# A change to a kernel

A Trainium2 kernel in raw Bass. Each change is traced through the code before it is run; then its result is given, and at the end why.

## The inputs

From the reference program:

~~~python
kernel_name = 'mk_adaln_d1_jaxref_r4_9f3fa3'
~~~

The reference program's inputs, by name, type and shape:

~~~text
L0_attn_x: float32 [1, 4096, 256]
L0_attn_mem: float32 [64, 256]
L0_attn_wq: float32 [256, 256]
L0_attn_wk: float32 [256, 256]
L0_attn_wv: float32 [256, 256]
L0_attn_wo: float32 [256, 256]
L0_attn_w1: float32 [1024, 256]
L0_attn_b1: float32 [1024]
L0_attn_w2: float32 [256, 1024]
L0_attn_b2: float32 [256]
L0_attn_lin1: float32 [256, 256]
L0_attn_lin2: float32 [256, 256]
L0_attn_alpha: float32 []
L0_attn_theta: float32 []
L0_ffn_wg: float32 [64, 256]
L0_ffn_shared_w1: float32 [1536, 256]
L0_ffn_shared_w2: float32 [256, 768]
L0_ffn_expert_w1: float32 [64, 1536, 256]
L0_ffn_expert_w2: float32 [64, 256, 768]
L0_c: float32 [1, 256]
L0_wmod: float32 [256, 1536]
~~~

## The kernel

This version passes the check below. Parts that the changes do not touch are left out, as marked.

~~~python
import math
from contextlib import ExitStack
import concourse.bass as bass
from concourse import mybir
F32 = mybir.dt.float32
F32R = mybir.dt.float32r
BF16 = mybir.dt.bfloat16
I32 = mybir.dt.int32
U32 = mybir.dt.uint32
ALU = mybir.AluOpType
ACT = mybir.ActivationFunctionType
AX = mybir.AxisListType.X
P = 128
D = 256
DC = D // P
HID = 1024
# ... lines 17 to 20 left out
TOKENS = 4096
TILES = TOKENS // P
CH = 512
TPC = CH // P
CHUNKS = TOKENS // CH
E = 64
# ... lines 27 to 42 left out
def wait_past(engine, sem, value):
    if isinstance(value, int) and value <= 0:
        return
    engine.wait_ge(sem, value)
def wait_apart(engine, sem, value, passed):
    engine.wait_ge(sem, value)
    engine.sem_inc(passed, 1)
def flat(a):
    names = "abcd"[:len(a.shape) - 1]
    return a.rearrange(f"p {' '.join(names)} -> p ({' '.join(names)})")
def mm_split(nc, out, w, x, first, last):
    pairs = ((w[0], x[0]), (w[0], x[1]), (w[1], x[0]))
    for i, (a, b) in enumerate(pairs):
        ins = nc.tensor.matmul(out, a, b, start=first and i == 0, stop=last and i == 2, skip_group_check=True)
    return ins
# ... lines 58 to 69 left out
def inverse_sqrt(dve, done, calls, y, var, t, part=range(RSQRT_OPS)):
# ... lines 71 to 82 left out
LINE = 256
SHIFT = 192
UNIT = 32
ROW_BYTES = -(-ROW * 4 // UNIT) * UNIT
def to_line(nc, where, name, used):
    over = used % LINE
    if over:
        where.enter_context(nc.sbuf_tensor(name, [P, (LINE - over) // 4], F32))
def shared_buffers(nc, ctx, inner):
    def sb(where, name, shape, dt=F32):
        return where.enter_context(nc.sbuf_tensor(name, shape, dt))
# ... lines 94 to 103 left out
        "b2c": sb(inner, "b2c", [P, DC]),
# ... lines 105 to 108 left out
def cut(pair, *at):
    return tuple(t[at] for t in pair)
def memory_stage(nc, T, buf, psum, S):
    with ExitStack() as ctx:
        def sb(name, shape, dt=F32):
            return ctx.enter_context(nc.sbuf_tensor("a_" + name, shape, dt))
        def split(name, shape):
            return sb(name + "_high", shape, F32R), sb(name + "_low", shape, F32R)
        w1T, w2T, mod, ident, b1c, b2c = (buf[k] for k in ("w1T", "w2T", "mod", "ident", "b1c", "b2c"))
# ... lines 118 to 145 left out
        om, dz, zb, sg = (buf["early"][:, p * HID:(p + 1) * HID] for p in range(4))
# ... lines 147 to 161 left out
        swaT = sb("swaT", [P, DC, P])
# ... lines 163 to 169 left out
        with ExitStack() as at_first:
            raw = [at_first.enter_context(nc.sbuf_tensor(f"a_raw{i}", [P, HID], F32))[:] for i in range(8)]
# ... lines 172 to 180 left out
        def bank(b, n=CH):
            return psum[b][:, 0:n]
# ... lines 183 to 185 left out
        def mm(out, lhsT, rhs, first, last):
            return nc.tensor.matmul(out, lhsT, rhs, start=first, stop=last, skip_group_check=True)
# ... lines 188 to 196 left out
        CLEARED = E // (TILES // 2)
# ... lines 198 to 203 left out
        def _(sp):
# ... lines 205 to 240 left out
            def keep_swaT(n):
                if known(n, 1):
                    sp.wait_ge(S("swaT"), n + 1)
                    sp.dma_start(T["swaT"][bass.ds((n - 1) * P, P), :], flat(swaT[:])).then_inc(S("swaT_out"), 16)
            def clear_slots(i):
                part = bass.ds(i * CLEARED, CLEARED)
# ... lines 247 to 283 left out
        def _(pool):
# ... lines 285 to 329 left out
            def body(n, q, pairs):
# ... lines 331 to 346 left out
                pool.wait_ge(S("om"), n + 1)
                pool.wait_ge(S("h"), n + 1)
                pool.tensor_tensor(om[:], h[:], om[:], ALU.mult).then_inc(S("h_om"), 1)
                pool.wait_ge(S("h_om"), n + 1)
                wait_past(pool, S("dz"), 2 * n)
                pool.tensor_tensor(gp[:], om[:], sg[:], ALU.add).then_inc(S("gp"), 1)
# ... lines 353 to 364 left out
        def _(act):
            act.wait_ge(S("cond_in"), 16)
            act.activation(cond_s[:], cond[:], ACT.Sigmoid).then_inc(S("cond_s"), 1)
            def weight_high(name, raw, high):
                act.wait_ge(S(name), 16)
                act.copy(high, raw).then_inc(S("w_high"), 1)
            def turned(n):
# ... lines 372 to 374 left out
                act.copy(flat(xT[:]), bank(6, D)).then_inc(S("xT"), 1)
                wait_past(act, S("z_mm"), 2 * n)
                act.copy(flat(xTs[0][:]), bank(6, D)).then_inc(S("xT_high"), 1)
            def normalise(n, p, loads):
                act.wait_ge(S(f"x_in{p}"), loads * 16)
                m = n - 1
                act.activation(psum[6][:, D:2 * D], x_in[p][:], ACT.Identity, scale=rstd[:, bass.ds(m, 1)],
                               bias=offset[:, bass.ds(m, 1)]).then_inc(S("xn"), 1)
            def error_high(m, pm):
                act.wait_ge(S("e"), m + 1)
                wait_past(act, S("dW_mm"), 4 * m - 4 - 4 * pm)
                act.copy(es[pm][0][:], e[:]).then_inc(S("e_high"), 1)
                act.wait_ge(S("eT_mm"), m + 1)
                wait_past(act, S("dh_mm"), 2 * m)
                act.copy(flat(eT[0][:]), bank(2, D)).then_inc(S("eT_high"), 1)
                wait_past(act, S("swaT_out"), (m - 1) * 16)
                act.copy(flat(swaT[:]), psum[2][:, D:2 * D]).then_inc(S("swaT"), 1)
# ... lines 392 to 407 left out
            def body(n, q, pairs):
# ... lines 409 to 420 left out
                if known(n, 1):
                    act.wait_ge(S("v_mm"), n + 1)
                    wait_past(act, S("o_mm"), n)
                    act.copy(v[:, p, :], bank(1, D)).then_inc(S("v"), 1)
# ... lines 425 to 427 left out
                act.copy(xms[q][0][:], xm[:]).then_inc(S("xm_high"), 1)
# ... lines 429 to 437 left out
                if not known(n, 1):
                    act.wait_ge(S("v_mm"), n + 1)
                    act.copy(v[:, p, :], bank(1, D)).then_inc(S("v"), 1)
# ... lines 441 to 443 left out
                act.activation(om[:], zb[:], ACT.Sigmoid, scale=-1.0).then_inc(S("om"), 1)
# ... lines 445 to 453 left out
                act.copy(flat(probT[:, 2:4, :, :]), bank(2)).then_inc(S("probT_hi"), 1)
                for g in range(2):
                    act.wait_ge(S("hT_mm"), 2 * n + g + 1)
                    wait_past(act, S("pred_mm"), n)
                    act.copy(flat(hT[0][:, 4 * g:4 * g + 4, :]), bank(3 + g)).then_inc(S("hT_high"), 1)
# ... lines 459 to 468 left out
                act.copy(hsp[p][0][:], h[:]).then_inc(S("h_high"), 1)
# ... lines 470 to 480 left out
                act.copy(swa[:], psum[7][:, D:2 * D]).then_inc(S("swa"), 1)
# ... lines 482 to 488 left out
            act.copy(flat(hT[0][:]), first_xT(buf)).then_inc(S("xT_first_high"), 1)
            dz_high(LAST, 0)
            for j in range(4):
                act.wait_ge(S("dW"), 4 * (LAST - 1) + j + 1)
                k, part = j // 2, slice((j % 2) * CH, (j % 2 + 1) * CH)
                act.copy(w1T[0][:, k, part], dW1T[:, k, part]).then_inc(S("w_high"), 1)
            for g in range(4):
                act.wait_ge(S("w2T_mm"), g + 1)
                act.copy(flat(w2T[0][:, 2 * g:2 * g + 2, :]), bank(W2T_AT[g])).then_inc(S("w_high"), 1)
            act.wait_ge(S("w_high"), 14)
        @block.vector
        def _(dve):
            def weight_low(i, raw, pair):
                dve.wait_ge(S("w_high"), i)
                dve.tensor_tensor(pair[1], raw, pair[0].bitcast(F32), ALU.subtract).then_inc(S("w_low"), 1)
# ... lines 504 to 542 left out
            def error_low(m, pm):
# ... lines 544 to 548 left out
                dve.wait_ge(S("swaT"), m + 1)
# ... lines 550 to 566 left out
            def gather_dW(b, into, banks, js=range(4)):
                for j in js:
                    part = into[:, j // 2, (j % 2) * CH:(j % 2 + 1) * CH]
                    dve.wait_ge(S("dW_mm"), 4 * b + j + 1)
                    wait_past(dve, S("dW"), 4 * b + j - 7)
                    dve.tensor_tensor(part, part, bank(banks[j]), ALU.add).then_inc(S("dW"), 1)
# ... lines 573 to 575 left out
            def body(n, q, pairs):
# ... lines 577 to 581 left out
                dve.tensor_tensor(kT[1][:, :, p, :], psum[0][:, D:2 * D].rearrange("p (c t) -> p c t", c=DC),
                                  kT[0][:, :, p, :].bitcast(F32), ALU.subtract).then_inc(S("qk"), 1)
# ... lines 584 to 604 left out
                for g in range(2):
                    dve.wait_ge(S("z_mm"), 2 * n + g + 1)
                    wait_past(dve, S("h"), n)
                    wait_past(dve, S("om"), n)
# ... lines 609 to 694 left out
            def w1_low(j):
                k, part = j // 2, slice((j % 2) * CH, (j % 2 + 1) * CH)
# ... lines 697 to 710 left out
        def _(pe):
# ... lines 712 to 735 left out
            def backward(m):
# ... lines 737 to 739 left out
                for g in range(2):
                    for k in range(DC):
                        ins = mm_split(nc, bank((7, 0)[g]), cut(eT, slice(None), k, slice(None)),
                                       cut(w2n, slice(None), k, slice(g * CH, (g + 1) * CH)), k == 0, k == DC - 1)
                    ins.then_inc(S("dh_mm"), 1)
            def gradient_w2(b, tiles, banks):
                pe.wait_ge(S("e_low"), b + len(tiles))
                pe.wait_ge(S("h_low"), b + len(tiles))
                for j in range(4):
                    yield j
                    for t in tiles:
                        ins = mm_split(nc, bank(banks[j]),
                                       cut(es[t], slice(None), slice((j // 2) * P, (j // 2 + 1) * P)),
                                       cut(hsp[t], slice(None), slice((j % 2) * CH, (j % 2 + 1) * CH)),
                                       t == tiles[0], t == tiles[-1])
                    ins.then_inc(S("dW_mm"), 1)
            def gradient_w1(b, tiles, banks):
                pe.wait_ge(S("xm_low"), b - 1 + len(tiles))
                pe.wait_ge(S("dz_low"), 2 * (b - 1 + len(tiles)))
                for j in range(4):
                    yield j
                    for t, at in enumerate(tiles):
                        ins = mm_split(nc, bank(banks[j]),
                                       cut(xms[at], slice(None), slice((j // 2) * P, (j // 2 + 1) * P)),
                                       cut(dzs[t], slice(None), slice((j % 2) * CH, (j % 2 + 1) * CH)),
                                       t == 0, at == tiles[-1])
                    ins.then_inc(S("dW_mm"), 1)
            def gradient(n, q):
                if q % 2 == 0:
                    part = gradient_w2(n - 2, (0, 1), (1, 2, 3, 4))
                else:
                    part = gradient_w1(n - 2, ((q + 1) % 4, (q + 2) % 4), (1, 2, 3, 4))
                for j in part:
# ... lines 773 to 778 left out
            def values(n):
# ... lines 780 to 783 left out
                for k in range(DC):
                    ins = mm_split(nc, bank(1, D), cut(xTs, slice(None), k, slice(None)),
                                   cut(wv, slice(None), k, slice(None)), k == 0, k == DC - 1)
                ins.then_inc(S("v_mm"), 1)
            def hidden_layer(n, g, ks):
                for k in ks:
                    ins = mm_split(nc, bank(5 + g), cut(xTs, slice(None), k, slice(None)),
                                   cut(w1T, slice(None), k, slice(g * CH, (g + 1) * CH)), k == 0, k == DC - 1)
                if ks[-1] == DC - 1:
                    ins.then_inc(S("z_mm"), 1)
            def body(n, q, pairs):
# ... lines 795 to 799 left out
                for j in range(4):
                    for k in range(DC):
                        ins = mm(psum[0][:, j * P:(j + 1) * P], wqk[:, j // 2, k, (j % 2) * P:(j % 2 + 1) * P],
# ... lines 803 to 813 left out
                for c in range(DC):
                    for i, (left, right) in enumerate(((0, 0), (0, 1), (1, 0))):
                        for b in range(2):
                            rows = slice(b * DH, (b + 1) * DH)
                            ins = mm(psum[3 + b][:, c * D:(c + 1) * D], qT[left][rows, c, :], kT[right][rows, c, :, :],
# ... lines 819 to 860 left out
                for c in range(DC):
                    for t in range(2):
                        for b in range(2):
                            hd = 2 * c + b
                            ins = mm(psum[5][b * DH:(b + 1) * DH, c * P:(c + 1) * P],
# ... lines 866 to 870 left out
                for k in range(HC):
# ... lines 872 to 875 left out
                    ins = mm_split(nc, bank(7, D), cut(hT, slice(None), k, slice(None)),
                                   cut(w2T, slice(None), k, slice(None)), k == 0, k == HC - 1)
# ... lines 878 to 881 left out
                for k in range(DC):
                    ins = mm(psum[7][:, D:2 * D], oT[:, k, :], woT[:, k, :], k == 0, k == DC - 1)
# ... lines 884 to 886 left out
            def last_w1(at, t, first, last):
                for j in range(4):
                    ins = mm_split(nc, bank(3 + j),
                                   cut(xms[at], slice(None), slice((j // 2) * P, (j // 2 + 1) * P)),
                                   cut(dzs[t], slice(None), slice((j % 2) * CH, (j % 2 + 1) * CH)), first, last)
# ... lines 892 to 919 left out
            for g in range(4):
                for j in (2 * g, 2 * g + 1):
                    ins = mm_split(nc, psum[W2T_AT[g]][:, (j % 2) * D:(j % 2 + 1) * D],
                                   cut(hsp[0], slice(None), slice(j * P, (j + 1) * P)),
                                   cut(es[0], slice(None), slice(None)), False, j % 2 == 1)
# ... lines 925 to 928 left out
            for j in range(HC):
                mm(psum[3][:, j:j + 1], dz_sum[:, j * P:(j + 1) * P], ones[:, 0:1], True, True)
            for j in range(DC):
                ins = mm(psum[3][:, HC + j:HC + j + 1], e_sum[:, j * P:(j + 1) * P], ones[:, 0:1], True, True)
            ins.then_inc(S("db_mm"), 1)
def token_stage(nc, ctx, T, buf, psum, S):
    def sb(name, shape, dt=F32):
        return ctx.enter_context(nc.sbuf_tensor("b_" + name, shape, dt))
# ... lines 937 to 943 stand in the diff
    s2T = split("s2T", [P, FC, D])
    to_line(nc, ctx, "b_shift_2", 2 * SHIFT - SHIFT)
    h2 = split("h2", [P, HC, CH])
    to_line(nc, ctx, "b_line", SHIFT)
    before = sb("before", [P, P], BF16)
    every = sb("every", [P, P], BF16)
    slot_base = sb("slot_base", [P, E])
    carry = sb("carry", [P, E])
    xT = sb("xT", [P, TPC, D])
# ... lines 953 to 964 stand in the diff
    gate = sb("gate", [P, TPC, E])
    rest = sb("rest", [P, TPC, E])
# ... lines 967 to 973 stand in the diff
    moments = sb("moments", [P, TPC, 2])
    rstd = sb("rstd", [P, TPC])
    half = sb("half", [P, TPC])
    lmax = sb("lmax", [P, TPC])
    gsum = sb("gsum", [P, TPC])
    grec = sb("grec", [P, TPC])
    top = sb("top", [P, TPC, TOPK])
    wsum = sb("wsum", [P, TPC])
    wrec = sb("wrec", [P, TPC])
# ... lines 983 to 988 stand in the diff
        return nc.tensor.matmul(out, lhsT, rhs, start=first, stop=last, skip_group_check=True)
    def wide(a, n):
        return a.unsqueeze(2).to_broadcast([P, TPC, n])
    def rows_of(a):
        return a.unsqueeze(1).to_broadcast([P, TPC, D])
    def block_of(a, k):
        return a[:, :, k * P:(k + 1) * P]
    def by_tile(a):
        return a.rearrange("p (t n) -> p t n", t=TPC)
    gT, sil, gTs = hidden, [hidden[:, FC + p, :] for p in range(2)], h2
    x2_last, hm_last = xT, swaT
    s1_flat = [flat(t[:]) for t in s1T]
    s1_raw, at = [], 0
    for t in (row[0], buf["last_row"], hT):
        n = min(math.prod(t.shape[1:]), DC * 2 * FFN - at)
        s1_raw.append((slice(at, at + n), flat(t[:])[:, 0:n]))
        at += n
    s2_raw = hidden[:, 0:FC // 2, :].rearrange("p j n -> p (j n)")
    base = g2
    x_rows = T["x"].rearrange("(c t p) d -> p (c t) d", p=P, t=TPC)
    xT_tiles = T["xT"].rearrange("(c t p) d -> p (c t) d", p=P, t=TPC)
    swaT_tiles = T["swaT"].rearrange("(c t p) d -> p (c t) d", p=P, t=TPC)
# ... lines 1011 to 1013 left out
    LIN2_BANK, LIN2_FIRST = (7, 0), (7, 2)
# ... lines 1015 to 1022 left out
    def sync(sp, first_weights):
# ... lines 1024 to 1028 left out
        def load_swaT(c):
            wait_past(sp, S("parts"), c)
            sp.dma_start(swaT[:], swaT_tiles[:, tiles(c), :]).then_inc(S("swaT_in"), 16)
        def load(c):
            wait_past(sp, S("x2"), c)
            sp.dma_start(x[:], x_rows[:, tiles(c), :]).then_inc(S("x_in"), 16)
# ... lines 1035 to 1044 stand in the diff
        sp.wait_ge(S("h2_low"), 4)
        sp.dma_start(s2_raw, T["s2T"].rearrange("p k n -> p (k n)")).then_inc(S("s2_in"), 16)
        load_xT(2)
        load_swaT(1)
        load(1)
        with sp.Fori(1, CHUNKS - 2) as c:
            load_xT(c + 2)
            load_swaT(c + 1)
            store(c)
            load(c + 1)
        load_swaT(CHUNKS - 1)
# ... lines 1056 to 1059 left out
    def gpsimd(pool):
# ... lines 1061 to 1069 left out
        def tokens(c, row, p=None):
            if p is not None and (not isinstance(c, int) or c > 2):
                wait_apart(pool, S(f"row_out{p}"), sent(c, p), S("passed_pool"))
            pool.tensor_copy(row[:, :, D + E:ROW].bitcast(I32), token[:].unsqueeze(2)).then_inc(S("row_id"), 1)
# ... lines 1074 to 1080 stand in the diff
            if at:
                wait_apart(pool, S(at[0]), at[1], S("passed_pool"))
        def scatter(c, row, index, ks, done, step=None):
            wait_apart(pool, S("weight"), c, S("passed_pool"))
            wait_apart(pool, S("row_x"), c, S("passed_pool"))
            wait_apart(pool, S("index"), c, S("passed_pool"))
            for k in ks:
                if step:
# ... lines 1089 to 1098 stand in the diff
            routed_chunk(c, 1, pace)
            routed_chunk(c + 1, 0, pace)
        def pace_last(c, k):
            at = (None, ("sh_mm", (c - 1) * 2 * FC + 5), ("sh_mm", (c - 1) * 2 * FC + 10), ("gate_mm", c + 1),
# ... lines 1103 to 1113 left out
    def scalar(act):
        def turned_rows(c, banks):
            for g in range(2):
                act.wait_ge(S("hT_mm"), 2 * c - 1 + g)
                act.copy(hT[:, :, g * D:(g + 1) * D],
                         bank(banks[g]).rearrange("p (k t) -> p k t", k=DC)).then_inc(S("hT"), 1)
        def late(c):
            act.wait_ge(S("hT"), 2 * c)
            act.copy(flat(hTs[0][:]), flat(hT[:])).then_inc(S("hT_high"), 1)
            act.wait_ge(S("lg"), c)
            act.activation(gate[:], lg[:], ACT.Exp).then_inc(S("gate_exp"), 1)
        def copy_rows(c, hm, row, p):
            wait_past(act, S(f"row_out{p}"), sent(c, p))
            act.copy(row[:, :, 0:D], hm[:]).then_inc(S("row_x"), 1)
        def gT_high(c, j):
            act.wait_ge(S("gT"), (c - 1) * FC + j + 1)
            act.copy(gTs[0][:, j, :], gT[:, j, :]).then_inc(S("gT_high"), 1)
        def silu(c, banks, j):
            act.wait_ge(S("sh_mm"), (c - 1) * 2 * FC + 2 * j + 1)
            wait_past(act, S("gT"), (c - 1) * FC + max(j - 1, 0))
            act.activation(sil[j % 2], bank(banks[2 * j]), ACT.Silu).then_inc(S("sil"), 1)
        def late_shared(c, banks):
            for j in range(FC):
                silu(c, banks, j)
                if j > 0:
                    gT_high(c, j - 1)
            gT_high(c, FC - 1)
        def x_high(c):
# ... lines 1142 to 1147 stand in the diff
                    act.wait_ge(S("z_mm"), c * HC + j + 1)
                    wait_past(act, S("so_mm"), 2 * (c - 1))
                    act.activation(hidden[:, j, :], bank((BANK_Z if after else BANK_FIRST)[j]), ACT.Silu, bias=b1c[:, j:j + 1])\
                       .then_inc(S("h2"), 1)
                if j > 0:
                    act.wait_ge(S("h2"), c * HC + j)
                    wait_past(act, S("om_mm"), 2 * c)
                    act.copy(h2[0][:, j - 1, :], hidden[:, j - 1, :]).then_inc(S("h2_high"), 1)
            if after:
                turned_rows(c, (0, 1))
                late(c)
            if not after:
                act.wait_ge(S("s1_in"), 16 * len(s1_raw))
                for cols, raw in s1_raw:
                    act.copy(s1_flat[0][:, cols], raw).then_inc(S("s1_high"), 1)
            if more:
                x_high(c + 1)
# ... lines 1165 to 1175 stand in the diff
                late_shared(c, BANK_SH)
        body(0, False, True)
        act.wait_ge(S("s2_in"), 16)
        act.copy(flat(s2T[0][:]), s2_raw).then_inc(S("s2_high"), 1)
# ... lines 1180 to 1199 left out
        act.copy(buf["last_row"][:, :, 0:D], hm_last[:]).then_inc(S("row_x"), 1)
        late_shared(CHUNKS, BANK_END)
    def vector(dve):
        def clamps():
            dve.tensor_scalar(mod[:, 4, :], mod[:, 4, :], 1.0, None, ALU.add)
            clamp = hm
            for j, g in enumerate((2, 5)):
# ... lines 1207 to 1217 left out
        def low(out, raw, high):
            return dve.tensor_tensor(out, raw, high.bitcast(F32), ALU.subtract)
        def x_low(c):
            dve.wait_ge(S("xT_high"), c)
            low(xTs[1][:], xT[:], xTs[0][:]).then_inc(S("xT_low"), 1)
        def h2_low(c):
            for g in range(4):
                dve.wait_ge(S("h2_high"), c * HC + 2 * g + 2)
                part = slice(2 * g, 2 * g + 2)
                low(flat(h2[1][:, part, :]), flat(hidden[:, part, :]), flat(h2[0][:, part, :]))\
                    .then_inc(S("h2_low"), 1)
        def scores(c, at):
# ... lines 1230 to 1233 left out
            dve.tensor_tensor(lg[:], lp, wide(lmax[:], E), ALU.subtract).then_inc(S("lg"), 1)
        def hT_low(c):
            dve.wait_ge(S("hT_high"), c)
            low(flat(hTs[1][:]), flat(hT[:]), flat(hTs[0][:])).then_inc(S("hT_low"), 1)
        def route(c, row, p=None):
# ... lines 1239 to 1249 left out
            for t in range(TPC):
                dve.match_replace(out=rest[:, t, :], in_to_replace=top[:, t, :], in_values=gate[:, t, :],
                                  imm_value=-1.0)
            dve.tensor_reduce(wsum[:], top[:], AX, ALU.add).then_inc(S("rest"), 1)
            dve.wait_ge(S("rest"), c)
            dve.tensor_scalar(wsum[:], wsum[:], F32_EPS, None, ALU.max)
            dve.tensor_scalar(chosen_b[:], rest[:], 0.0, None, ALU.is_lt)
            dve.tensor_scalar(chosen[:], rest[:], 0.0, None, ALU.is_lt).then_inc(S("chosen"), 1)
# ... lines 1258 to 1263 left out
        def slots_of(c, index, p=None):
# ... lines 1265 to 1272 left out
            dve.scalar_tensor_tensor(out=fits[:], in0=rank[:], scalar=float(CAP), in1=chosen[:],
                                     op0=ALU.is_lt, op1=ALU.mult)
            dve.tensor_tensor(slot[:], slot_base[:].unsqueeze(1).to_broadcast([P, TPC, E]), rank[:], ALU.subtract)\
               .then_inc(S("fits"), 1)
            dve.wait_ge(S("fits"), c)
            dve.tensor_tensor(slot[:], slot[:], fits[:], ALU.mult).then_inc(S("slot"), 1)
# ... lines 1279 to 1286 left out
        def merge(c):
            dve.wait_ge(S("gated"), 4 * c + 2)
            dve.tensor_tensor(g1[:], g1[:], swaT[:], ALU.mult)
            dve.wait_ge(S("gated"), 4 * c + 4)
            dve.tensor_tensor(g2[:], g2[:], om[:], ALU.mult).then_inc(S("parts"), 1)
            dve.wait_ge(S("parts"), c + 1)
            dve.tensor_tensor(g1[:], g1[:], g2[:], ALU.add).then_inc(S("merged"), 1)
        def gT_low(c, j):
            dve.wait_ge(S("gT_high"), (c - 1) * FC + j + 1)
            low(gTs[1][:, j, :], gT[:, j, :], gTs[0][:, j, :]).then_inc(S("gT_low"), 1)
        def gated(c, banks, j):
# ... lines 1298 to 1300 left out
            dve.tensor_tensor(gT[:, j, :], bank(banks[2 * j + 1]), sil[j % 2], ALU.mult).then_inc(S("gT"), 1)
        def shared(c, banks):
            for j in range(FC):
                gated(c, banks, j)
# ... lines 1305 to 1307 left out
        def base_rows(c, merges, x2, base=base):
            dve.wait_ge(S("merged"), merges)
            for g in range(2):
                dve.wait_ge(S("so_mm"), 2 * c - 1 + g)
                if not isinstance(c, int) or c < CHUNKS:
                    wait_past(dve, S("base_out"), (c - 1) * 16)
# ... lines 1314 to 1317 left out
                dve.tensor_tensor(base[:, 2 * g:2 * g + 2, :], base[:, 2 * g:2 * g + 2, :],
                                  x2[:, 2 * g:2 * g + 2, :], ALU.add).then_inc(S("base"), 1)
        def residual(c, x2, hm, last):
            dve.wait_ge(S("x_in"), 16 * (c + 1))
            for g in range(2):
                dve.wait_ge(S("mT_mm"), 2 * c + g + 1)
                if g == 0 and not last:
                    wait_past(dve, S("base"), 2 * c)
                dve.tensor_tensor(x2[:, 2 * g:2 * g + 2, :], bank((5 if last else 2) + g).rearrange("p (t d) -> p t d", t=2),
# ... lines 1327 to 1329 left out
            dve.tensor_tensor(x2[:], x2[:], x[:], ALU.add).then_inc(S("x2"), 1)
            dve.wait_ge(S("x2"), c + 1)
            for t in range(TPC):
                ins = dve.bn_stats(stats[:, t, :], x2[:, t, :])
# ... lines 1334 to 1343 left out
            for t in range(TPC):
                ins = dve.tensor_scalar(hm[:, t, :], x2[:, t, :], moments[:, t, 0:1], rstd[:, t:t + 1],
                                        ALU.subtract, ALU.mult)
            ins.then_inc(S("hn"), 1)
            dve.wait_ge(S("hn"), c + 1)
            dve.tensor_tensor(hm[:], hm[:], rows_of(mod[:, 4, :]), ALU.mult).then_inc(S("hscaled"), 1)
            dve.wait_ge(S("hscaled"), c + 1)
            dve.tensor_tensor(hm[:], hm[:], rows_of(mod[:, 3, :]), ALU.add).then_inc(S("hm"), 1)
        def body(c, after, more, p=None):
            h2_low(c)
            if after:
# ... lines 1355 to 1357 left out
            else:
                for i, (cols, raw) in enumerate(s1_raw):
                    dve.wait_ge(S("s1_high"), i + 1)
                    low(s1_flat[1][:, cols], raw, s1_flat[0][:, cols]).then_inc(S("s1_low"), 1)
                x_low(c + 1)
            for m in range(DC):
                dve.wait_ge(S("om_mm"), 2 * c + m + 1)
# ... lines 1365 to 1370 stand in the diff
                shared(c, BANK_SH)
            merge(c)
            if not after:
                dve.wait_ge(S("s2_high"), 1)
                low(flat(s2T[1][:]), s2_raw, flat(s2T[0][:])).then_inc(S("s2_low"), 1)
            if more:
                if after:
                    x_low(c + 1)
                    base_rows(c, c + 1, x2)
                residual(c, x2, hm, False)
            else:
                for j in (0, 1):
                    gated(c, BANK_LAST, j)
                residual(c, x2_last, hm_last, True)
        for g in range(4):
# ... lines 1386 to 1391 stand in the diff
        with dve.Fori(3, LAST, 2) as c:
            body(c, True, True, 1)
            body(c + 1, True, True, 0)
        body(LAST, True, False, 1)
# ... lines 1396 to 1406 left out
        base_rows(CHUNKS - 1, CHUNKS, x2)
        shared(CHUNKS, BANK_END)
        base_rows(CHUNKS, CHUNKS, x2_last, last_base(buf))
    def tensor(pe):
        def turn(out, src):
            return nc.tensor.transpose(out, src, ident[:])
        def turn_rows(c, hm, banks=(0, 1)):
            pe.wait_ge(S("hm"), c)
            for g in range(2):
                for b in range(4):
                    k, t = b // 2, 2 * g + b % 2
                    ins = turn(psum[banks[g]][:, b * P:(b + 1) * P], hm[:, t, k * P:(k + 1) * P])
                ins.then_inc(S("hT_mm"), 1)
        def gates(c, at=2):
            pe.wait_ge(S("hT"), 2 * c)
            for t in range(TPC):
                for k in range(DC):
                    ins = mm(psum[at][:, t * E:(t + 1) * E], hT[:, k, t * P:(t + 1) * P], wgT[:, k, :],
                             k == 0, k == DC - 1)
            ins.then_inc(S("gate_mm"), 1)
        def ranks(c):
            pe.wait_ge(S("chosen"), c)
            flat = chosen_b[:].rearrange("p t e -> p (t e)")
            mm(psum[1][:, 0:TPC * E], every[:], flat, True, True)
            mm(psum[1][:, D:D + TPC * E], before[:], flat, True, True).then_inc(S("rank_mm"), 1)
        def shared_up(c, banks, step, blocks=range(2 * FC)):
            for i in blocks:
                j, part = i // 2, i % 2
# ... lines 1435 to 1437 left out
                col = (FC + j if part == 0 else j) * P
                for k in range(DC):
                    ins = mm_split(nc, bank(banks[i]), cut(s1T, slice(None), k, slice(col, col + P)),
                                   cut(hTs, slice(None), k, slice(None)), k == 0, k == DC - 1)
                ins.then_inc(S("sh_mm"), 1)
        def shared_down(c, order=((0, 0, range(FC)), (0, 1, range(FC)), (1, 0, range(FC)), (1, 1, range(FC)))):
            seen = -1
            for g, t, ks in order:
                for k in ks:
# ... lines 1447 to 1449 left out
                    ins = mm_split(nc, psum[6 + g][:, t * D:(t + 1) * D],
                                   cut(gTs, slice(None), k, slice((2 * g + t) * P, (2 * g + t + 1) * P)),
                                   cut(s2T, slice(None), k, slice(None)), k == 0, k == FC - 1)
# ... lines 1453 to 1457 left out
        def amid(c, i):
            if i == 0:
                routed(c)
            if i == 1:
                pe.wait_ge(S("om"), 2 * c + 2)
# ... lines 1463 to 1466 left out
        def before_merge(c, i):
            if i == 0:
                routed(c)
                pe.wait_ge(S("om"), 2 * c + 2)
# ... lines 1471 to 1477 left out
        def at_end(c, i):
# ... lines 1479 to 1481 left out
                ranks(c)
            if i == 5:
                pe.wait_ge(S("carry"), c * TPC)
            if i == 6:
# ... lines 1486 to 1493 stand in the diff
            for j in js:
                if not after and j >= 4:
                    pe.wait_ge(S("w2T_low"), j - 3)
                if j in (2, 3):
                    wait_past(pe, S("x2_raw"), 2 * c - 3 + j)
                if j == 6 and after:
                    wait_past(pe, S("base_raw"), 2 * c - 2)
                for k in range(DC):
                    ins = mm_split(nc, bank((BANK_Z if after else BANK_FIRST)[j]), cut(w1T, slice(None), k, slice(j * P, (j + 1) * P)),
                                   [block_of(a, k) for a in xTs], k == 0, k == DC - 1)
                ins.then_inc(S("z_mm"), 1)
# ... lines 1505 to 1512 stand in the diff
                turn_rows(c, hm)
            pe.wait_ge(S("h2"), c * HC + 7)
            gate_of_attention(c, 1)
            if after:
                gates(c)
            pe.wait_ge(S("h2"), c * HC + 5)
            for m in range(DC):
                for k in range(HC):
                    if m == 0 and k % 2 == 0:
                        pe.wait_ge(S("h2_low"), c * 4 + k // 2 + 1)
                    ins = mm_split(nc, bank(3 + m), cut(w2T, slice(None), k, slice(m * P, (m + 1) * P)),
                                   cut(h2, slice(None), k, slice(None)), k == 0, k == HC - 1)
# ... lines 1525 to 1536 stand in the diff
            if last:
                shared_up(c, BANK_LAST, lambda i: before_merge(c, i), range(4))
            if not after:
                hidden_layer(1, True, range(AHEAD))
            pe.wait_ge(S("merged"), c + 1)
            for g in range(2):
                for b in range(4):
                    t, k = 2 * g + b // 2, b % 2
                    ins = turn(psum[(5 if last else 2) + g][:, b * P:(b + 1) * P], g1[:, t, k * P:(k + 1) * P])
                ins.then_inc(S("mT_mm"), 1)
# ... lines 1547 to 1550 left out
        pe.wait_ge(S("s1_low"), len(s1_raw))
# ... lines 1552 to 1575 left out
def expert_stage(nc, ctx, T, buf, held, psum, S, B):
    def sb(name, shape, dt=F32):
        return ctx.enter_context(nc.sbuf_tensor("c_" + name, shape, dt))
# ... lines 1579 to 1590 left out
    to_line(nc, ctx, "c_shift", LINE - SHIFT)
    w2s = [split(f"w2s{p}", [P, FC, D]) for p in range(2)]
    to_line(nc, ctx, "c_shift_2", SHIFT)
# ... lines 1594 to 1600 left out
    H = FC // 2
# ... lines 1602 to 1604 left out
    def quarter(j):
        return slice(j * REST, (j + 1) * REST)
    def mm(out, lhsT, rhs, first, last):
        return nc.tensor.matmul(out, lhsT, rhs, start=first, stop=last, skip_group_check=True)
# ... lines 1609 to 1628 left out
    def first_weights(sp):
        sp.wait_ge(B("lin_mm"), 4 * CHUNKS)
# ... lines 1631 to 1633 left out
    def sync(sp):
# ... lines 1635 to 1637 left out
        def step(n, q, i):
            first = isinstance(n, int) and n < RING
# ... lines 1640 to 1658 left out
            if isinstance(n, int) and n == 1:
                sp.wait_ge(B("base"), 2 * CHUNKS)
                out_rows = T["out"][0:TOKENS, :].rearrange("(c t p) d -> p (c t) d", p=P, t=TPC)
                sp.dma_start(out_rows[:, TOKENS // P - TPC:TOKENS // P, :], last_base(buf)).then_inc(S("base_out"), 16)
# ... lines 1663 to 1668 left out
    def scalar(act):
# ... lines 1670 to 1674 left out
        def g_high(n, q, g):
            act.wait_ge(S("gT"), 2 * n + g + 1)
            wait_past(act, S("y_mm"), n - 1)
            act.copy(gTs[q % 2][0][:, g * H:(g + 1) * H, :], gT[q][:, g * H:(g + 1) * H, 0:P]).then_inc(S("g_high"), 1)
        def step(n, q, i):
# ... lines 1680 to 1683 left out
            act.copy(xT[p][:, :, 0:P], by_block[:, 0])
            act.copy(xT[p][:, :, P:CAP], by_block[:, 1, :, quarter(q % QUAD)]).then_inc(S("xT"), 1)
            if not isinstance(n, int) or n >= 1:
# ... lines 1687 to 1691 left out
            act.copy(flat(w2s[p][0][:]), flat(w2[q])).then_inc(S("w2_high"), 1)
# ... lines 1693 to 1696 left out
    def vector(dve):
        def low(out, raw, high):
            return dve.tensor_tensor(out, raw, high.bitcast(F32), ALU.subtract)
        def product(n, q, i, g):
            dve.wait_ge(S("sil"), 2 * n + g + 1)
            dve.wait_ge(S("h_mm"), 4 * n + 2 * g + 2)
            if g == 0 and (not isinstance(n, int) or n >= RING):
# ... lines 1704 to 1706 left out
        def g_low(n, q, g):
            part = slice(g * H, (g + 1) * H)
            dve.wait_ge(S("g_high"), 2 * n + g + 1)
            low(gTs[q % 2][1][:, part, :], gT[q][:, part, 0:P], gTs[q % 2][0][:, part, :]).then_inc(S("g_low"), 1)
# ... lines 1711 to 1722 left out
        def step(n, q, i):
            static = isinstance(n, int)
# ... lines 1725 to 1737 left out
            low(flat(w2s[q % 2][1][:]), flat(w2[q]), flat(w2s[q % 2][0][:])).then_inc(S("w2_low"), 1)
# ... lines 1739 to 1744 left out
    def gpsimd(pool):
# ... lines 1746 to 1751 left out
        def step(n, q, i):
            if q % QUAD == 0 and not isinstance(n, int):
                wait_apart(pool, S("added"), n * 32, S("passed_pool"))
# ... lines 1755 to 1758 left out
            wait_apart(pool, S("y_rest"), groups_of(n) if isinstance(n, int) else quad_of(q, i) + 1, S("passed_pool"))
            wait_apart(pool, S("y"), n + 1, S("passed_pool"))
            add(y[q][:], x[q][:, D + E:ROW].bitcast(U32))
            wait_apart(pool, S(f"token_in{q}"), (i + 1) * 16, S("passed_pool"))
            add(y_rest[p][quarter(j), :], token_rest[q][:, 1:2].bitcast(U32))
        last_slot = pool.to_reg(E * CAP - 1)
        def level(k, at, count):
            wait_apart(pool, S(at), count, S("passed_pool"))
            scatter_rows(pool, T, buf["last_row"], buf["last_index"], (k,), last_slot, lambda k: B(f"level{k}"))
        def held_level(k, at, count):
            wait_apart(pool, S(at), count, S("passed_pool"))
# ... lines 1770 to 1778 left out
        pool.wait_ge(B("base_out"), 16 * (CHUNKS - 1))
        pool.wait_ge(S("base_out"), 16)
        experts(pool, step)
    def tensor(pe):
# ... lines 1783 to 1802 left out
        def up(n, p, g):
            for part in range(2):
                wait_past(pe, S("sil" if part == 0 else "gT"), 2 * n - 1 + g)
# ... lines 1806 to 1886 left out
def kernel(**inputs):
# ... lines 1888 to 1923 left out
    T = {k: nc.dram_tensor("in_" + k, v.shape, mybir.dt.from_np(v.dtype), kind="ExternalInput").ap()
         for k, v in arrays.items()}
    T["out"] = nc.dram_tensor("out_rows", (TOKENS + CAP, D), F32, kind="ExternalOutput").ap()
    T["xT"] = nc.dram_tensor("xT_tiles", (TOKENS, D), F32, kind="Internal").ap()
    T["swaT"] = nc.dram_tensor("swaT_tiles", (TOKENS, D), F32, kind="Internal").ap()
# ... lines 1929 to 1932 left out
~~~

## The check

Each version is built for the chip and then run in the instruction-level simulator with its race detector on. The run must end, and the outputs must be finite and agree with the reference within bounds. A version can fail by a data race, a semaphore race, a deadlock, NaN or inf, wrong values, a read of memory that it has not written, or a refusal by the build. The simulator fills memory that was never written with NaN and refuses most reads of bytes that still belong to an earlier tile.

## Change 1, to the kernel above

~~~diff
--- before.py
+++ after.py
@@ -937,7 +937,7 @@
     def split(name, shape):
         return sb(name + "_high", shape, F32R), sb(name + "_low", shape, F32R)
     w1T, w2T, mod, ident, b1c, b2c = (buf[k] for k in ("w1T", "w2T", "mod", "ident", "b1c", "b2c"))
-    linT = sb("linT", [P, 2, DC, D])
+    linT_high = sb("linT_high", [P, 2, DC, D], F32R)
     wgT = sb("wgT", [P, DC, E])
     s1T = split("s1T", [P, DC, 2 * FFN])
     to_line(nc, ctx, "b_shift", LINE - 2 * SHIFT % LINE)
@@ -953,12 +953,14 @@
     xTs = [t[:].rearrange("p j n -> p (j n)").rearrange("p (t d) -> p t d", t=TPC) for t in buf["pair"]]
     swaT = sb("swaT", [P, TPC, D])
     hidden = buf["early"][:].rearrange("p (j n) -> p j n", j=HC)
-    om = sb("om", [P, TPC, D])
-    g1 = sb("g1", [P, TPC, D])
-    g2 = sb("g2", [P, TPC, D])
+    with ExitStack() as plain:
+        om, g1, g2 = (plain.enter_context(nc.sbuf_tensor("b_" + name, [P, TPC, D], F32)) for name in ("om", "g1", "g2"))
+    low_swaT, high_swaT, high_om = (sb(name, [P, TPC, D], F32R) for name in ("low_swaT", "high_swaT", "high_om"))
     x = sb("x", [P, TPC, D])
     x2 = sb("x2", [P, TPC, D])
-    hm = sb("hm", [P, TPC, D])
+    with ExitStack() as plain:
+        hm = plain.enter_context(nc.sbuf_tensor("b_hm", [P, TPC, D], F32))
+    low_om = sb("low_om", [P, TPC, D], F32R)
     hT = sb("hT", [P, DC, CH])
     hTs = split("hT", [P, DC, CH])
     lg = sb("lg", [P, TPC, E])
@@ -967,7 +969,7 @@
     chosen = sb("chosen", [P, TPC, E])
     chosen_b = sb("chosen_b", [P, TPC, E], BF16)
     rank = sb("rank", [P, TPC, E])
-    fits = sb("fits", [P, TPC, E])
+    fits = rest
     slot = sb("slot", [P, TPC, E])
     token = sb("token", [P, TPC], I32)
     stats = sb("stats", [P, TPC, 6])
@@ -983,6 +985,10 @@
     slot8 = sb("slot8", [P, TPC, TOPK])
     index = [sb(f"index{p}", [P, TPC, TOPK], U32) for p in range(2)]
     row = [sb(f"row{p}", [P, TPC, ROW]) for p in range(2)]
+    sb("low_shift", [P, SHIFT // 12])
+    linT = (linT_high, sb("linT_low", [P, 2, DC, D], F32R))
+    lin_raw = x2[:].rearrange("p t d -> p (t d)")
+    swaTs, oms = (high_swaT, low_swaT), (high_om, low_om)
     def bank(b, n=CH):
         return psum[b][:, 0:n]
     def mm(out, lhsT, rhs, first, last):
@@ -1035,10 +1041,10 @@
         def store(c):
             sp.wait_ge(S("base"), 2 * c)
             sp.dma_start(out_rows[:, tiles(c - 1), :], base[:]).then_inc(S("base_out"), 16)
+        sp.dma_start(lin_raw, T["linT"].rearrange("p a k d -> p (a k d)")).then_inc(S("lin_in"), 16)
+        load_swaT(0)
         for cols, raw in s1_raw:
             sp.dma_start(raw, T["s1T"].rearrange("p k n -> p (k n)")[:, cols]).then_inc(S("s1_in"), 16)
-        load_swaT(0)
-        sp.dma_start(linT[:], T["linT"]).then_inc(S("lin_in"), 16)
         sp.dma_start(wgT[:], T["wgT"]).then_inc(S("wg_in"), 16)
         load(0)
         load_xT(1)
@@ -1074,7 +1080,16 @@
             wait_apart(pool, S("row_id"), c, S("passed_pool"))
             pool.tensor_scalar(token[:], token[:], float(CH), None, ALU.add).then_inc(S("token"), 1)
             wait_apart(pool, S("token"), c, S("passed_pool"))
+        def split_swaT(c):
+            wait_apart(pool, S("swaT_in"), 16 * (c + 1), S("passed_pool"))
+            if not isinstance(c, int) or c > 0:
+                wait_apart(pool, S("mT_mm"), 2 * c, S("passed_pool"))
+            pool.tensor_copy(flat(high_swaT[:]), flat(swaT[:])).then_inc(S("swaT_high"), 1)
+            wait_apart(pool, S("swaT_high"), c + 1, S("passed_pool"))
+            pool.tensor_tensor(flat(low_swaT[:]), flat(swaT[:]), flat(high_swaT[:]).bitcast(F32), ALU.subtract).then_inc(S("swaT_low"), 1)
         def pace(c, k):
+            if k == 4:
+                split_swaT(c + 1)
             at = (None, ("sh_mm", (c - 1) * 2 * FC + 9), ("sh_mm", c * 2 * FC), ("so_mm", 2 * c),
                   ("z_mm", (c + 1) * HC + 5), ("lin_mm", (c + 1) * 4 + 1), ("om_mm", (c + 1) * 2 + 1),
                   ("om_mm", (c + 1) * 2 + 2))[k]
@@ -1089,10 +1104,14 @@
                     step(c, k)
                 scatter_rows(pool, T, row, index, (k,), last_slot, done)
         last_slot = pool.to_reg(E * CAP - 1)
-        pool.wait_ge(S("s1_low"), len(s1_raw))
+        pool.wait_ge(S("lin_in"), 16)
+        pool.tensor_copy(flat(linT[0][:]), lin_raw).then_inc(S("lin_high"), 1)
         def routed_chunk(c, p, step):
             tokens(c, row[p], p)
             scatter(c, row[p], index[p], range(TOPK), lambda k: S(f"row_out{p}"), step)
+        split_swaT(0)
+        pool.wait_ge(S("s1_low"), len(s1_raw))
+        split_swaT(1)
         routed_chunk(1, 1, pace)
         routed_chunk(2, 0, pace)
         with pool.Fori(3, LAST, 2) as c:
@@ -1142,6 +1161,12 @@
             act.wait_ge(S("xT_in"), 16 * c)
             wait_past(act, S("z_mm"), c * HC)
             act.copy(xTs[0][:], xT[:]).then_inc(S("xT_high"), 1)
+        def om_high(c):
+            wait_past(act, S("mT_mm"), 2 * c)
+            wait_past(act, S("base_out"), (c - 1) * 16)
+            for m in range(DC):
+                act.wait_ge(S("om"), 2 * c + m + 1)
+                act.copy(block_of(high_om, m), block_of(om, m)).then_inc(S("om_high"), 1)
         def body(c, after, more, p=None):
             for j in range(HC + 1):
                 if j < HC:
@@ -1165,11 +1190,10 @@
             if after:
                 copy_rows(c, hm, row[p], p)
             for g, (dst, banks) in enumerate(((g1, (5, 6)), (g2, LIN2_BANK if after else LIN2_FIRST))):
+                if g == 1:
+                    om_high(c)
                 for m in range(DC):
-                    act.wait_ge(S("lin_mm"), c * 4 + 2 * g + m + 1)
-                    wait_past(act, S("mT_mm"), 2 * c)
-                    if g == 1:
-                        wait_past(act, S("base_out"), (c - 1) * 16)
+                    act.wait_ge(S("lin_mm"), c * 4 + 2 * g + (m + 1 if g else DC))
                     act.activation(block_of(dst, m), by_tile(bank(banks[m])), ACT.Sigmoid)\
                        .then_inc(S("gated"), 1)
             if after and more:
@@ -1365,6 +1389,8 @@
                 wait_past(dve, S("parts"), c)
                 dve.tensor_scalar(block_of(om, m), by_tile(bank(3 + m)), b2c[:, m:m + 1], None, ALU.add)\
                    .then_inc(S("om"), 1)
+                dve.wait_ge(S("om_high"), 2 * c + m + 1)
+                low(block_of(low_om, m), block_of(om, m), block_of(high_om, m)).then_inc(S("om_low"), 1)
             if after:
                 slots_of(c, index[p], p)
             if after and more:
@@ -1386,6 +1412,8 @@
             low(flat(w2T[1][:, 2 * g:2 * g + 2, :]), bank(W2T_AT[g]), flat(w2T[0][:, 2 * g:2 * g + 2, :]))\
                 .then_inc(S("w2T_low"), 1)
         clamps()
+        dve.wait_ge(S("lin_high"), 1)
+        low(flat(linT[1][:]), lin_raw, flat(linT[0][:])).then_inc(S("lin_low"), 1)
         body(0, False, True)
         body(1, True, True, 1)
         body(2, True, True, 0)
@@ -1486,8 +1514,22 @@
                 pe.wait_ge(S("base_raw"), 2 * c - 2)
         def gate_of_attention(c, m):
             for k in range(DC):
-                ins = mm(bank(5 + m), linT[:, 0, k, m * P:(m + 1) * P], block_of(swaT, k), k == 0, k == DC - 1)
+                ins = mm_split(nc, bank(5 + m), cut(linT, slice(None), 0, k, slice(m * P, (m + 1) * P)),
+                               [block_of(a, k) for a in swaTs], k == 0, k == DC - 1)
             ins.then_inc(S("lin_mm"), 1)
+        def gate_of_memory(c, banks):
+            for k in range(DC):
+                pe.wait_ge(S("om_high"), 2 * c + k + 1)
+                for a, part in enumerate((0, 1)):
+                    for m in range(DC):
+                        mm(bank(banks[m]), linT[part][:, 1, k, m * P:(m + 1) * P], block_of(high_om, k),
+                           k == 0 and a == 0, False)
+                pe.wait_ge(S("om_low"), 2 * c + k + 1)
+                for m in range(DC):
+                    ins = mm(bank(banks[m]), linT[0][:, 1, k, m * P:(m + 1) * P], block_of(low_om, k),
+                             False, k == DC - 1)
+                    if k == DC - 1:
+                        ins.then_inc(S("lin_mm"), 1)
         def hidden_layer(c, after, js):
             if after:
                 pe.wait_ge(S("xT_low"), c)
@@ -1505,8 +1547,8 @@
         def body(c, after, last=False, begun=0):
             hidden_layer(c, after, range(begun, HC))
             if not after:
-                pe.wait_ge(S("lin_in"), 16)
-            pe.wait_ge(S("swaT_in"), 16 * (c + 1))
+                pe.wait_ge(S("lin_low"), 1)
+            pe.wait_ge(S("swaT_low"), c + 1)
             pe.wait_ge(S("h2"), c * HC + 6)
             gate_of_attention(c, 0)
             if after:
@@ -1525,12 +1567,7 @@
                 ins.then_inc(S("om_mm"), 1)
             if after:
                 ranks(c)
-            for k in range(DC):
-                pe.wait_ge(S("om"), 2 * c + k + 1)
-                for m in range(DC):
-                    ins = mm(bank((LIN2_BANK if after else LIN2_FIRST)[m]), linT[:, 1, k, m * P:(m + 1) * P], block_of(om, k), k == 0, k == DC - 1)
-                    if k == DC - 1:
-                        ins.then_inc(S("lin_mm"), 1)
+            gate_of_memory(c, LIN2_BANK if after else LIN2_FIRST)
             if after and not last:
                 shared_up(c, BANK_SH, lambda i: amid(c, i))
                 shared_down(c)
~~~

### Trace

1. Hunks in order.
- `linT` becomes `linT_high`, F32R.
- `om`, `g1`, `g2` are allocated in a closed ExitStack, then `low_swaT`, `high_swaT`, `high_om` take the same bytes. `hm` likewise lies under `low_om`.
- `fits = rest`.
- `low_shift` and `linT_low` are added at the end, and `lin_raw` is x2.
- SP loads `lin_raw` and swaT first.
- Pool gains `split_swaT`, called in `pace` at k == 4 and twice before the loop, plus the linT high copy.
- ACT gains `om_high`, and its gate waits change.
- DVE gains `low_om` and the linT low part.
- PE uses three-product matmuls in `gate_of_attention` and `gate_of_memory`, and waits on `lin_low` and `swaT_low`.

2. Overlays. All six tensors are [P, 4, 256] at 4 bytes, so om = low_swaT, g1 = high_swaT, g2 (also `base`) = high_om, hm = low_om. Each pair needs its lifetimes checked.

3. Can om be written while PE still reads low_swaT? DVE writes om(c) after `om_mm` 2c+1. PE issues `gate_of_attention(c, 0)` and `(c, 1)` before the om_mm matmuls, and the Trainium skill, in its TensorE page, states that matmuls start and complete in program order. The om_mm count therefore covers both gates.

4. Can g1 be written over high_swaT too early? The old wait for m = 0 was lin_mm 4c+1, with gate 1 still reading. The new wait is `(m + 1 if g else DC)`, so g = 0 waits for 4c+2 for both m. For c=0 that is 2, for c=3 it is 14, for c=7 it is 30: both attention gates done. The removed `mT_mm` 2c wait is covered, since mT of c-1 precedes these gates on PE.

5. Reverse direction: `split_swaT(c)` overwrites g1 and om of c-1. It waits for `mT_mm` 2c, which is both groups of chunk c-1, the last reads of g1. The reads of om (DVE merge, ACT om_high, DVE low) all precede `merged`, which PE waits for before mT. For c=0 there is no earlier user. The source waits for `swaT_in` 16(c+1). The second Pool op waits for `swaT_high` c+1, so the warning that Pool instructions do not order the Q7 cores is met.

6. swaT itself: `load_swaT(c+1)` waits for parts c+1. Pool's reads of swaT(c) lead to swaT_low, then lin_mm, gated and parts, so the reload is ordered behind them. At the end hm_last = swaT is written in residual(LAST), after merge(LAST), and split 7 is long done.

7. high_om over g2 and base. `om_high(c)` waits for mT_mm 2c (merge of c-1 finished with g2) and base_out 16(c-1). For c=3 that is 32, stores 1 and 2, and base_rows(2) is the last writer. Its writes precede store(2). g2(c) is then written at lin_mm 4c+3. In `gate_of_memory` the first lin_mm increment is at k=1, m=0 of the low_om product. All eight high_om matmuls stand ahead of it, and PE waited for om_low 2c+2, so DVE's read of high_om is over too. The second block waits for 4c+4. Ordered.

8. low_om over hm. Readers of hm(c-1) are PE `turn_rows(c, hm)`, before om_mm(c), and ACT `copy_rows(c, hm, ...)`, printed before the gate loop. DVE writes low_om after om_mm and after om_high 2c+m+1, which ACT, strict FIFO, performs after copy_rows. The new hm(c) comes in residual after merge, which needs gated 4c+4, thus lin_mm 4c+4, the last low_om read. `clamp = hm` is used before body(0) on DVE.

9. Does DVE's new block on om_high close a cycle? ACT needs lin_mm 4c+2 and om 2c+m+1, which DVE increments just before its wait. lin_mm 4c+2 needs swaT_low c+1 from Pool. In numbers: split 0 and 1 come before routed_chunk(1), pace(1,4) gives split 2, pace(2,4) split 3. Fori(3, 7, 2) runs c=3 and 5, with splits 4, 5, 6, 7. All eight exist.

10. Pace trip c=3: k=3 waits for so_mm 6, in body 3. k=4 does split 4: swaT_in 80 after parts 4, and mT_mm 8 at the end of body 3. Then z_mm 37 is met, then lin_mm 17 in body 4, which needs swaT_low 5, just given. No cycle. `s1_low` sits between split 0 and split 1. body(0) needs only split 0 and split 1 needs body(0)'s end, so this start also runs.

11. base_out now gates lin_mm through om_high. For c=7 it needs 96, store(6). The loop issues store(1) to store(5), and the tail lines after `load_swaT(CHUNKS - 1)` are left out. `first_weights` waits for lin_mm 32, so store(6) would have to be issued before it. That order is not visible, though store(6)'s data is ready as early as body 6. For the middle trips, store(c) follows load_swaT(c+1) at parts c+1, and the copies it needs come from DVE body(c). Satisfied.

12. Who writes the new operands? `lin_raw` (x2) is filled by DMA. Pool waits for lin_in 16 and writes linT high, shape 1024 per partition. DVE waits for lin_high 1 and writes linT low, and PE waits for lin_low 1. x2 is first overwritten in residual(0), later on DVE, with Pool's read ordered by lin_high. high_om and low_om are covered by om_high and om_low per k. Nothing is read unwritten.

13. Matmul legality: every product pairs F32R with F32R, N = 512, one bank. Starts: k == 0 and a == 0, once per bank. Banks 7 and 0 (or 7 and 2) are distinct, so neither clears the other. Three products are formed: high·high, low·high, high·low. Values should match within the bounds. Pool writing F32R in SBUF touches no PSUM; how Pool rounds to F32R the Trainium skill does not say.

14. `fits = rest`: rest(c) is read by the `chosen_b` and `chosen` ops, then fits is written on DVE after rank, and its reader waits for `fits`. The next match_replace is later on DVE, behind merge(c)'s wait for `parts` c+1, an increment that DVE makes after that read. Lines 1258 to 1263 and 1279 to 1286 are left out; a reader of rest between cannot be excluded, but the printed uses allow the merge.

15. Space: +4096 for linT_low, +64 for low_shift, −1024 for fits, net +3136 bytes. The total cannot be formed. Tensors after fits shift; early expert loads may touch them, unseen. Six semaphores are added, count unseen.

16. Weighing. No printed fault was found. The riskiest access is g1 over high_swaT, closed by the `DC` term in the lin_mm wait; next is the om_high block, closed by `om` being incremented ahead of it. What remains is unseen: space, the sync tail and Pool's F32R output. The forecast is a pass.

Verdict before the run: it passes the check (chance of passing: 77 in 100).

### Result

The version passed the check. It also gave the right result on a Trainium2 chip.

## Why change 1 passed

A near version failed with a data race:

~~~text
PsumBankConflict: PSUM bank conflict (core 0): Activation READ(bank3) and the earlier DVE READ(bank3) both use PSUM bank 3, partitions 0-31, and nothing orders them: the earlier instruction is DVE instruction #1253 and engine Activation is only synchronized with DVE instructions through #1248.
[cut]
~~~

From that version to this one:

~~~diff
--- before.py
+++ after.py
@@ -1166,7 +1166,6 @@
             wait_past(act, S("base_out"), (c - 1) * 16)
             for m in range(DC):
-                act.wait_ge(S("om_mm"), 2 * c + m + 1)
-                act.activation(block_of(high_om, m), by_tile(bank(3 + m)), ACT.Identity, bias=b2c[:, m:m + 1])\
-                   .then_inc(S("om_high"), 1)
+                act.wait_ge(S("om"), 2 * c + m + 1)
+                act.copy(block_of(high_om, m), block_of(om, m)).then_inc(S("om_high"), 1)
         def body(c, after, more, p=None):
             for j in range(HC + 1):
@@ -1392,5 +1391,4 @@
                    .then_inc(S("om"), 1)
                 dve.wait_ge(S("om_high"), 2 * c + m + 1)
-                dve.wait_ge(S("om"), 2 * c + m + 1)
                 low(block_of(low_om, m), block_of(om, m), block_of(high_om, m)).then_inc(S("om_low"), 1)
             if after:
~~~

The easiest place to break was reading the `om` result out of PSUM. PE leaves it in `bank(3 + m)`, and DVE evacuates it with `by_tile(bank(3 + m))` into `block_of(om, m)`. In this version ACT never reads that bank for `high_om`. `act.wait_ge(S("om"), 2 * c + m + 1)` holds it until DVE's evacuation has completed, and `act.copy(block_of(high_om, m), block_of(om, m))` then reads SBUF.

The near version waited only for `om_mm`, the same event that releases DVE, and ran `act.activation` on `by_tile(bank(3 + m))`. Both engines could then read bank 3 together. The message says so: Activation READ(bank3) against DVE READ(bank3), DVE instruction #1253, with Activation synchronized only through #1248. #1253 is likely the `om` `tensor_scalar` for m = 0. The rule comes from the message and from the Trainium skill's PSUM page: two engines on one bank and quadrant collide, reads against reads included, and on trn2 colliding reads mostly return wrong data.

The dropped DVE wait on `om` is harmless here: `om_high` reaches 2c+m+1 only after ACT has waited for `om` 2c+m+1, so the `om_high` wait implies it. In the near version it did not, because `om_high` followed `om_mm` alone.

The trace in hindsight. The forecast was right, but no step asked which engines read banks 3 and 4. Step 9 quotes the deciding order, "om 2c+m+1, which DVE increments just before its wait", only to exclude a cycle; step 16 repeats it and ranks g1 over high_swaT as riskiest. Step 2 is false in "All six tensors": its list has eight names in four places (om, g1, g2, hm and low_swaT, high_swaT, high_om, low_om). Recounts of steps 4, 7, 10, 11 and 15 agree: 14 and 30, 32, 37 and 17, 96, net 3136 bytes. The pass settles the doubts of steps 11, 14 and 15, which rested on left-out lines, and, for these inputs, Pool's F32R rounding in step 13.

To carry over. When a change adds a second engine as consumer of a matmul result, list every engine that reads that PSUM bank and check that a semaphore orders them, even read against read. If the new consumer reads the SBUF copy instead, check that it waits for the copy's semaphore, not the matmul's.
